# A change to a kernel

A Trainium2 kernel in raw Bass. Each change is traced through the code before it is run; then its result is given, and at the end why.

## The inputs

From the reference program:

~~~python
kernel_name = 'mk_gnn_resnorm_d2_gnn_r16_25a2c8'
~~~

The reference program's inputs, by name, type and shape:

~~~text
x: float32 [3125, 256]
src: int32 [103125]
dst: int32 [103125]
L0_gnn_Wq: float32 [256, 256]
L0_gnn_bq: float32 [256]
L0_gnn_Wk: float32 [256, 256]
L0_gnn_bk: float32 [256]
L0_gnn_Wv: float32 [256, 256]
L0_gnn_bv: float32 [256]
L0_gnn_Wp: float32 [256, 256]
L0_gnn_bp: float32 [256]
L0_gnn_ln_g: float32 [256]
L0_gnn_ln_b: float32 [256]
L0_gnn_W1: float32 [1024, 256]
L0_gnn_b1: float32 [1024]
L0_gnn_W2: float32 [256, 1024]
L0_gnn_b2: float32 [256]
L1_gnn_W_s: float32 [256, 256]
L1_gnn_W_t: float32 [256, 256]
L1_gnn_W_attn: float32 [1, 256]
L1_gnn_W_fc: float32 [256, 256]
L1_gnn_b_fc: float32 [256]
~~~

## The kernel

This version passes the check below. Parts that the changes do not touch are left out, as marked.

~~~python
from contextlib import ExitStack
import numpy as np
import concourse.bass as bass
from concourse import mybir
ALU = mybir.AluOpType
ACT = mybir.ActivationFunctionType
AX = mybir.AxisListType.X
F32 = mybir.dt.float32
BF16 = mybir.dt.bfloat16
I32 = mybir.dt.int32
I16 = mybir.dt.int16
P = 128
N_NODES = 3125
C = 256
H = 8
HD = C // H
FF = 4 * C
KC = C // P
NF = FF // P
E_DRAWN = 50000
N_EDGES = 2 * E_DRAWN + N_NODES
W = -(-N_NODES // P)
NP = W * P
FAKE = NP - 1
T = -(-N_EDGES // P)
TB = -(-T // P)
TPAD = TB * P
WN = N_NODES // W
G = 30
S = 10
THIRDS = G // S
PAIRS = G // 2
SLOTS = S // 2
FLIGHT = 5
AHEAD = 9
# ... lines 36 to 42 stand in the diff
SPAN = 2 * R
LOOKED = THIRDS * SPAN
STREAM = (R, R, R)
VISITS = 678
LOW = 512
CW = C + 2
ROW = CW + C
# ... lines 50 to 52 left out
CLIP = 10.0 * float(HD) ** 0.5
SCORE_SCALE = 1.0 / float(HD) ** 0.5
# ... lines 55 to 57 left out
assert W % NB == 0 and TPAD >= T + 2 * G and G == THIRDS * S and WN * W == N_NODES and VISITS > W * BLOCKS + 2
def build(nc, io):
    ctx = ExitStack()
    with ctx:
        def sb(name, shape, dt=F32):
            return ctx.enter_context(nc.sbuf_tensor("sb_" + name, shape, dt))
        def psum(name, shape, dt=F32):
            return ctx.enter_context(nc.psum_tensor("ps_" + name, shape, dt))
        def sem(name):
            return ctx.enter_context(nc.semaphore(name))
# ... lines 68 to 72 left out
        lo_rows = dram("lo_rows", [TPAD, P], BF16)
        x_edges = dram("x_edges", [P, TPAD * C])
        feat_rows = dram("feat_rows", [NP, C])
        dst_short = dram("dst_short", [TPAD, P], I16)
# ... lines 77 to 79 left out
        iota_b = sb("iota_b", [P, P], BF16)
# ... lines 81 to 101 left out
        lng = sb("lng", [P, KC])
        lnb = sb("lnb", [P, KC])
        attn = sb("attn", [P, C])
        attn_lo = sb("attn_lo", [P, C])
        attn_hi = sb("attn_hi", [P, C])
        eps = sb("eps", [P, 1])
        floor = sb("floor", [P, 2 * H])
# ... lines 109 to 115 stand in the diff
        x1 = ring[:]
        y_batch = wide[:, 0:NB, 0:C]
        target = wide[:, NB:2 * NB, 0:CW]
        parts = sb("parts", [P, W, 3, CW], BF16)
        visit_parts = parts[:, NB:NB + 2]
        ring_flat = ring[:].rearrange("p w c -> p (w c)")
        early = ring_flat
        dst_rows = early[:, 0:TPAD].bitcast(I32).rearrange("p (b e) -> p b e", b=TB)
        src_i = early[:, TPAD:2 * TPAD].bitcast(I32)
        dst_i = early[:, 2 * TPAD:3 * TPAD].bitcast(I32)
        src_hi = early[:, 3 * TPAD:4 * TPAD]
        tcon_at, grid = 4 * TPAD, W * TB
# ... lines 128 to 142 left out
        slots = sb("slots", [P, 2 * R * CW])
        stage = slots[:, 0:6 * 2 * C].rearrange("p (j c) -> p j c", j=6)
        idx = sb("idx", [P, G], I32)
        bits = sb("bits", [P, HALVES + 1, R, P], BF16)
        drow = bits[:, 0:HALVES].bitcast(I16)
        away = bits[:, HALVES]
        lo_t = bits[:, 0:THIRDS]
        hi_g = bits[:, THIRDS:5].rearrange("p b j e -> p (b j e)")[:, 0:THIRDS * R * 3 * W].rearrange("p (c n) -> p c n", c=THIRDS)
        dst_g = sb("dst_g", [P, G])
        ex_g = sb("ex_g", [P, LOOKED])
        onehot = sb("onehot", [P, R, P])
        prod = sb("prod", [P, 3, 2 * C])
        score = sb("score", [P, FLIGHT, 2, H])
        msg = sb("msg", [P, R, C + H])
        zbuf = wide[:, :, 0:CW]
        sums_in = wide
        dots = sb("dots", [P, 3, G])
        low_dots = sb("low_dots", [P, 2, G])
# ... lines 161 to 214 left out
        pn = psum("pn", [P, 512])
# ... lines 216 to 222 left out
        tables = sem("tables")
# ... lines 224 to 248 left out
        drow_in = [[sem(f"drow_in{L}_{h}") for h in range(HALVES)] for L in range(2)]
# ... lines 250 to 275 left out
        t_ready = sem("t_ready")
        zs = sem("zs")
        ev = sem("ev")
        ea = sem("ea")
        ep = sem("ep")
        slow_flag = sem("slow_flag")
        sv = sem("sv")
# ... lines 283 to 288 stand in the diff
        dsplit = sem("dsplit")
        sp_seen, act_seen = sem("sp_seen"), sem("act_seen")
        dve_seen = sem("dve_seen")
        feat_stored = sem("feat_stored")
        lo_set = sem("lo_set")
        lo_stored = sem("lo_stored")
        x_out = [sem(f"x_out{c}") for c in range(THIRDS)]
# ... lines 296 to 331 left out
        def visit_value(eng, field, v):
            row, top = FIELDS[field]
            return eng.value_load(vtab[0:1, bass.ds(v + row * VISITS, 1)], min_val=0, max_val=top)
        def visit_registers(eng, name, *fields):
            regs = [eng.alloc_register(f"{name}_{field}") for field in fields]
            def fetch(v):
                for field, reg in zip(fields, regs):
                    eng.reg_load(reg, vtab[0:1, bass.ds(v + FIELDS[field][0] * VISITS, 1)])
            def value():
                return [eng.snap(reg, min_val=0, max_val=FIELDS[field][1]) for field, reg in zip(fields, regs)]
            return fetch, value
        def visit_count(eng):
            return eng.value_load(vtot[0:1, 0:1], min_val=W, max_val=VISITS - 2)
        def last_visit(eng):
            return eng.value_load(vtot[0:1, 1:2], min_val=W - 1, max_val=VISITS - 2)
        def visit_before(eng):
            return eng.value_load(vtot[0:1, 2:3], min_val=W - 2, max_val=VISITS - 3)
# ... lines 349 to 352 left out
        def landed(eng, L, total, v, p):
            eng.wait_ge(gathered[p], (v + total) * 32 + 32 if L else v * 32 + 32)
        def pair(p):
            return slice(2 * (p % FLIGHT), 2 * (p % FLIGHT) + 2)
        def half(h):
            return slice(h * R, (h + 1) * R)
# ... lines 359 to 370 left out
        EARLY = (PAIRS + 1) // 2
# ... lines 372 to 401 left out
        ZS = steps(["dots", "low", "masked", "kept", "added"])
        DS = steps(["ex", "part0", "left1", "part1", "left2", "part2"])
        feats = ring
        weights = parts[:].rearrange("p w a c -> p (w a c)").bitcast(F32)[:, 0:G * P].rearrange("p (j n) -> p j n", j=G)
        late = px[:, 5, 0:C]
        tbank = [pa, pn]
# ... lines 408 to 410 left out
        spare_b = parts[:].rearrange("p w a c -> p (w a c)")
# ... lines 412 to 414 left out
        small_at = free_at + PIECE * P
        block_ends = spare[0:NBLK, small_at:small_at + 2]
        block_diag = spare[0:NBLK, small_at + 2:small_at + 2 + 2 * NBLK].rearrange("p (a k) -> p a k", a=2)
        block_at = small_at + 2 + 2 * NBLK
        block_n = spare[:, block_at:block_at + 2 * BLOCKS].rearrange("p (a k) -> p a k", a=2)
        excess = spare[:, block_at + 2 * BLOCKS:block_at + 5 * BLOCKS]
# ... lines 421 to 428 stand in the diff
        hi_ex = spare_b[:, hi_at + 2 * G * W:hi_at + 5 * G * W].rearrange("p (a n j) -> p a n j", a=3, j=G)
        ex_parts = spare_b[:, hi_at + 5 * G * W:hi_at + 5 * G * W + 3 * G].rearrange("p (a j) -> p a j", a=3)
        ex_at = -(-(hi_at + 5 * G * W + 3 * G) // 32) * 16
        ex_v, kept, left0, left1, left2 = [spare[:, ex_at + i * G:ex_at + (i + 1) * G] for i in range(5)]
        lefts = [left0, left1, left2]
        assert ex_at + 5 * G <= W * 3 * CW // 2
        GRAPH = [(src_i[:], io["src"]), (dst_i[:], io["dst"]), (dst_rows, io["dst_r"].rearrange("(b p) e -> p b e", p=P)),
                 (src_rows, io["src_r"].rearrange("(b p) e -> p b e", p=P)),
                 (block_rows, io["dst_r"][0:BLOCKS * G, :].rearrange("(k t) e -> k (t e)", t=PIECE))]
# ... lines 438 to 440 left out
        def _(sp):
# ... lines 442 to 446 left out
            with sp.Fori(0, W // NB) as it:
                sp.wait_ge(xt_used, it * NB + 1)
                sp.sem_inc(sp_seen, 1)
                for s in range(NB):
                    sp.dma_start(xt[:, s], io["xt"][bass.ds(it * NB + s, 1)].rearrange("o p k n -> p (o k) n")).then_inc(xt_in[s], 16)
# ... lines 452 to 458 left out
            total = visit_count(sp)
            def edge_pass(L):
                width = CW if L else C
                all_parts = (L + 1) * (W // NB) * 16 + 1
                def indices(tile, c):
                    sp.dma_start(idx[:, c * S:(c + 1) * S], io["src"][:, bass.ds(tile + c * S, S)]).then_inc(idx_in[L][c], 16)
                def rows(tile, h):
                    sp.dma_start(drow[:, h].rearrange("p j e -> p (j e)"),
                                 dst_short[bass.ds(tile + h * R, R), :].rearrange("j e -> (j e)").partition_broadcast(P)).then_inc(drow_in[L][h], 16)
                def node_parts(node, parity):
                    sp.dma_start(visit_parts[:, bass.ds(parity, 1), :, 0:width].rearrange("p o a c -> p (o a) c"),
                                 part_rows[bass.ds(node, P), :, 0:width]).then_inc(node_in[L], 16)
                def fetched(v, pairs):
                    for p in pairs:
                        landed(sp, L, total, v, p)
                        sp.sem_inc(sp_seen, 1)
                def features_out(v, tile, c):
# ... lines 476 to 478 left out
                    sp.dma_start(x_edges[:, bass.ds((tile + c * SPAN) * C, STREAM[c] * C)].rearrange("p (j c) -> p j c", j=STREAM[c]),
                                 proj_kept[c][:, 0:STREAM[c], CW:ROW]).then_inc(x_out[c], 16)
                def products_out(v):
# ... lines 482 to 486 left out
                    sp.dma_start(y_rows[bass.ds(node, P), :], y_stage).then_inc(y_stored, 16)
# ... lines 488 to 494 left out
                def visit(v, earlier=None):
# ... lines 496 to 498 left out
                    for h in range(HALVES):
                        sp.wait_ge(far[L], v * HALVES + h + 2)
# ... lines 501 to 520 left out
                def run():
# ... lines 522 to 532 left out
                    for c in range(THIRDS):
                        sp.wait_ge(idx_in[L][c], total * 16 + 16)
                        sp.sem_inc(sp_seen, 1)
                    for h in range(HALVES):
                        sp.wait_ge(drow_in[L][h], total * 16 + 16)
                        sp.sem_inc(sp_seen, 1)
                    sp.wait_ge(node_in[L], total * 16 + 16)
# ... lines 540 to 543 left out
            def load_inputs(it):
                sp.dma_start(xw[:], io["x"][bass.ds(it * (NB * P), NB * P), :].rearrange("(w p) c -> p w c", p=P)).then_inc(xw_in, 16)
            def load_sums(it):
                sp.dma_start(y_batch, y_rows[bass.ds(it * (NB * P), NB * P), :].rearrange("(w p) c -> p w c", p=P)).then_inc(y_in, 16)
            sp.wait_ge(tables, 2)
            sp.dma_start(y_rows[N_NODES:NP, :].unsqueeze(0),
                         zeros[:, 0:C].unsqueeze(1).broadcast_to([1, NP - N_NODES, C])).then_inc(y_clear, 16)
# ... lines 551 to 556 left out
            sp.wait_ge(y_stored, total * 16 + 1)
            sp.sem_inc(sp_seen, 1)
            load_sums(0)
            def store_rows(it):
                for s in range(NB):
# ... lines 562 to 565 left out
                    sp.dma_start(proj_rows[bass.ds(it * (NB * P) + s * P, P), 0:CW], row[:, s]).then_inc(proj_stored, 16)
                    sp.dma_start(narrow_rows[bass.ds(it * (NB * P) + s * P, P), :], row[:, s]).then_inc(proj_stored, 16)
# ... lines 568 to 572 left out
            def keep(it):
                sp.wait_ge(nv, it * NV + NVS["x1", NB - 1] + 1)
                sp.sem_inc(sp_seen, 1)
                sp.dma_start(proj_rows[bass.ds(it * (NB * P), NB * P), CW:ROW].rearrange("(s p) c -> p s c", p=P), hn[:]).then_inc(x1_in, 16)
# ... lines 577 to 595 left out
            for c in range(THIRDS):
                sp.wait_ge(x_out[c], total * 16 + 1)
                sp.sem_inc(sp_seen, 1)
            sp.wait_ge(slots_free[1], total * PAIRS + PAIRS)
            sp.sem_inc(sp_seen, 1)
            for i in range(NB):
                some = slice(i * W // NB, (i + 1) * W // NB)
                sp.dma_start(x1[:, some], proj_rows[i * W // NB * P:(i + 1) * W // NB * P, CW:ROW].rearrange("(w p) c -> p w c", p=P)).then_inc(x1_back[i], 16)
            def stream(tile, c):
                sp.dma_start(x_streamed[c][:, 0:STREAM[c], :],
                             x_edges[:, bass.ds((tile + c * SPAN) * C, STREAM[c] * C)].rearrange("p (j c) -> p j c", j=STREAM[c])).then_inc(x_in[c], 16)
            def low_rows(tile):
                sp.dma_start(lo_row, lo_rows[bass.ds(tile, LOOKED), :].rearrange("(c j) e -> c (j e)", c=THIRDS)[:, 0:R * P].partition_broadcast(P)).then_inc(lo_in, 16)
            def indices(tile, c):
                at, n = 2 * GATHERED[c][0], 2 * len(GATHERED[c])
                sp.dma_start(idx[:, at:at + n], io["src"][:, bass.ds(tile + at, n)]).then_inc(idx_in[2][c], 16)
            def features(v):
                node = visit_value(sp, "node", v)
                sp.dma_start(x1_rows, proj_rows[bass.ds(node, P), CW:ROW]).then_inc(x1_row_in, 16)
            def output_out(v):
# ... lines 616 to 620 left out
                sp.dma_start(io["out"][bass.ds(node, WN), :], out_stage[0:WN, :]).then_inc(out_stored, 16)
# ... lines 622 to 664 left out
            sp.wait_ge(lo_in, total * 16 + 16)
            sp.sem_inc(sp_seen, 1)
            for c in range(THIRDS):
                sp.wait_ge(x_in[c], total * 16)
                sp.sem_inc(sp_seen, 1)
            for c in (0, 1):
                sp.wait_ge(idx_in[2][c], total * 16)
                sp.sem_inc(sp_seen, 1)
            output_out(last_visit(sp))
            sp.wait_ge(out_stored, total * 16 + 1)
            sp.sem_inc(sp_seen, 1)
        @block.gpsimd
        def _(pool):
            pool.wait_ge(tables, 9)
# ... lines 679 to 682 left out
            total = visit_count(pool)
# ... lines 684 to 719 left out
            with pool.Fori(0, W // NB) as it:
# ... lines 721 to 728 left out
                pool.tensor_tensor(batch, batch, bp[:].unsqueeze(1).broadcast_to([P, NB, C]), ALU.add).then_inc(npl, 1)
# ... lines 730 to 733 left out
                pool.tensor_tensor(xw[:], xw[:], b2[:].unsqueeze(1).broadcast_to([P, NB, C]), ALU.add).then_inc(npl, 1)
# ... lines 735 to 750 left out
        def _(pe):
            pe.wait_ge(tables, TABLES["blocks"])
            pe.matmul(px[:, 2, 0:2 * NBLK], ones[0:NBLK, :], block_diag.rearrange("p a k -> p (a k)"), start=True, stop=True).then_inc(tab_pe, 1)
            pe.wait_ge(tables, TABLES["linked"])
            pe.matmul(pn[0:W - 1, 0:1], wf[0:1, 2, 0:W - 1], ones[0:1, 0:1], start=True, stop=True)
            pe.matmul(pn[0:W - 1, 1:2], wf[0:1, 3, 0:W - 1], ones[0:1, 0:1], start=True, stop=True).then_inc(tab_pe, 1)
            pe.wait_ge(tables, TABLES["past"])
# ... lines 758 to 761 left out
            pe.wait_ge(tables, TABLES["read"])
            pe.wait_ge(s_qkv, 16 * len(QKV))
            with pe.Fori(0, W // NB) as it:
                for s in range(NB):
# ... lines 766 to 770 left out
                    for k in range(KC):
                        mm = pe.matmul(px[:, b + 1, 0:C], xt[:, s, k, :], wqkv[:, k, 2 * C:3 * C], start=(k == 0), stop=(k == KC - 1))
                    mm.then_inc(xt_used, 1)
# ... lines 774 to 776 left out
            total = visit_count(pe)
            def expand(L, width, parity, v, p):
                if p == 0:
                    pe.wait_ge(node_in[L], v * 16 + 16)
                if p % RING == 0:
                    pe.wait_ge(hot_t[L], v * HALVES + p // RING + 2)
# ... lines 783 to 786 left out
                for i in (0, 1):
                    into = px[:, p % FLIGHT, i * C:i * C + width] if L == 0 else px[:, 2 * (p % RING) + i, 0:width]
                    for a in range(3):
                        mm = pe.matmul(into, hots_t[L][:, 2 * p + i, :], flat(visit_parts[:, bass.ds(parity, 1), a, 0:width]),
                                       start=(a == 0), stop=(a == 2))
                mm.then_inc(expd[L], 1)
            def sum_pair(v, p, earlier):
# ... lines 794 to 800 left out
                for i, j in enumerate(flight(p)):
                    mm = pe.matmul(into[:, 0:C + H], onehot[:, j, :], sums_in[:, 2 * (p % FLIGHT) + i, :], start=(p % EARLY == 0 and i == 0), stop=True,
                                   skip_group_check=True)
                mm.then_inc(summed, 1)
# ... lines 805 to 807 left out
            def sums_transposed(v):
                pe.wait_ge(nd, v * ND + NDS["agg"])
                pe.wait_ge(wp_act, v * 2 + 1)
                for c in range(KC):
                    mm = pe.transpose(pn[:, c * P:(c + 1) * P], normed[:, c * P:(c + 1) * P], ident[:])
                mm.then_inc(wp_pe, 1)
            def sums_projected(v):
                pe.wait_ge(wp_act, v * 2 + 2)
                for c in range(KC):
                    mm = pe.matmul(pn[:, C:2 * C], tr[:, 0, c, :], wp[:, c, :], start=(c == 0), stop=(c == KC - 1))
                mm.then_inc(wp_pe, 1)
# ... lines 819 to 845 left out
            sums_transposed(last_visit(pe))
            sums_projected(last_visit(pe))
            def transposed(bank, rows_s):
                for c in range(KC):
                    mm = pe.transpose(bank[:, c * P:(c + 1) * P], rows_s[:, c * P:(c + 1) * P], ident[:])
                mm.then_inc(nt, 1)
            with pe.Fori(0, W // NB) as it:
                def after_act(name, s=None):
                    pe.wait_ge(na, it * NA + NAS[name if s is None else (name, s)])
                def after_dve(name, s=None):
                    pe.wait_ge(nv, it * NV + NVS[name if s is None else (name, s)] + 1)
# ... lines 857 to 861 left out
                def mlp_in(s):
# ... lines 863 to 865 left out
                    for f in range(NF):
                        for c in range(KC):
                            mm = pe.matmul(px[:, 2 * (s % 2) + f // 4, (f % 4) * P:(f % 4 + 1) * P], w1[:, c, f * P:(f + 1) * P],
                                           tr[:, s, c, :], start=(c == 0), stop=(c == KC - 1))
                    mm.then_inc(nt, 1)
                def mlp_out(s):
# ... lines 872 to 874 left out
                    for f in range(NF):
                        mm = pe.matmul(px[:, 4 + s % 2, 0:C], hid[:, s % 2, f, :], w2[:, f, :], start=(f == 0), stop=(f == NF - 1))
                    mm.then_inc(nt, 1)
# ... lines 878 to 888 left out
                for s in range(NB):
                    after_act("x1T", s)
                    if s >= 4:
                        pe.wait_ge(ndot, it * NB + (s - 4) + 2)
                    for c in range(KC):
                        mm = pe.matmul(px[:, s % 4, :], tr[:, s, c, :], wst[:, c, :], start=(c == 0), stop=(c == KC - 1))
                    mm.then_inc(nt, 1)
# ... lines 896 to 903 stand in the diff
                pe.wait_ge(shift_set, 1)
                pe.transpose(pa[0:1, 0:P], top[:, 0:1], ident[:]).then_inc(shift_pe, 1)
            def top_spread():
                pe.wait_ge(shift_set, 2)
                pe.matmul(pa[:, P:P + 1], ones_row[:], top[0:1, 1:2], start=True, stop=True).then_inc(shift_pe, 1)
            def scored(v, earlier=None, second=False):
                parity = visit_value(pe, "parity", v)
                for p in range(PAIRS):
# ... lines 912 to 916 left out
                    if earlier is not None and p >= PAIRS - HALVES:
                        denominators(earlier, p - (PAIRS - HALVES))
            pe.wait_ge(t_ready, 1)
            pe.matmul(pn[:, 0:3 * W], zeros[:, 0:P], zeros[:, P:P + 3 * W], start=True, stop=True, skip_group_check=True)
            scored(0)
            scored(1, 0, second=True)
            with pe.Fori(0, total - 2) as u:
                scored(pe.snap(u + 2), pe.snap(u + 1))
            for g in range(HALVES):
                denominators(last_visit(pe), g)
            def sum_rows(v, p):
# ... lines 928 to 933 left out
                for i in (0, 1):
                    mm = pe.matmul(into, weights[:, 2 * p + i, :], x_slots(p)[:, i, :], start=(i == 0 and p % EARLY == 0), stop=True,
                                   skip_group_check=True)
                mm.then_inc(slots_free[2], 1)
            def look(v):
                pe.wait_ge(low_hot, v + 1)
                for c in range(THIRDS):
                    for j in range(R):
                        mm = pe.matmul(px[:, c, j * 3 * W:(j + 1) * 3 * W], lo_t[:, c, j, :], recip3.rearrange("p a w -> p (a w)"), start=True, stop=True)
                mm.then_inc(looked, 1)
# ... lines 944 to 946 left out
            def out_transposed(w):
                pe.wait_ge(gv, w * GV + GVS["agg"])
                for c in range(KC):
                    mm = pe.transpose(pn[:, c * P:(c + 1) * P], agg[:, c * P:(c + 1) * P], ident[:])
                mm.then_inc(gt, 1)
            def out_projected(w):
                pe.wait_ge(ga, w * GA + GAS["aggT"])
                for c in range(KC):
                    mm = pe.matmul(pn[:, C:2 * C], tr[:, 0, c, :], wfc[:, c, :], start=(c == 0), stop=(c == KC - 1))
                mm.then_inc(gt, 1)
# ... lines 957 to 979 left out
        def _(act):
# ... lines 981 to 987 left out
            with act.Fori(0, W // NB) as it:
                for s in range(NB):
                    act.wait_ge(kv_row_ready, it * NB + s + 1)
                    act.dma_start(kv_rows[bass.ds(it * (NB * P) + s * P, P), :], stage[:, s, :]).then_inc(kv_stored[s], 16)
                act.wait_ge(split_v, it * SPLITS + SPLITS)
                act.sem_inc(act_seen, 1)
# ... lines 994 to 998 left out
            total = visit_count(act)
# ... lines 1000 to 1003 left out
            def node_distances(L, v, h):
                act.wait_ge(drow_in[L][h], v * 16 + 16)
                act.wait_ge(expd[L], v * PAIRS + (h + 1) * RING)
                act.sem_inc(act_seen, 1)
                act.activation(hots_t[L][:, half(h), :], drow[:, h], ACT.Abs, bias=nn_tab[:, bass.ds(v, 1)]).then_inc(far[L], 1)
            def node_onehots(L, v, h):
                act.wait_ge(far[L], v * HALVES + h + 2)
                act.activation(hots_t[L][:, half(h), :], hots_t[L][:, half(h), :], ACT.Relu, bias=1.0, scale=-1.0).then_inc(hot_t[L], 1)
            def edge_distances(t0, v, p):
                act.wait_ge(hot[0], v * PAIRS + p + 1)
                act.sem_inc(act_seen, 1)
                for i, j in enumerate(flight(p)):
                    ins = act.activation(away[:, j, :], iota_w[:], ACT.Abs, bias=ndst_f[:, bass.ds(t0 + (2 * p + i), 1)])
                ins.then_inc(far_e, 1)
            def edge_onehots(v, p):
                act.wait_ge(far_e, v * PAIRS + p + 1)
                act.wait_ge(summed, v * PAIRS + p + 1 + FLIGHT - RING)
                act.activation(onehot[:, places(p), :], away[:, places(p), :], ACT.Relu, bias=1.0, scale=-1.0).then_inc(hot[0], 1)
            def exps(v, p):
                act.wait_ge(clp1, v * PAIRS + p + 1)
                act.wait_ge(summed, v * PAIRS + p + 1)
                act.activation(sums_in[:, pair(p), C:C + H], score[:, p % FLIGHT], ACT.Exp, scale=SCORE_SCALE).then_inc(exp1, 1)
            def window_nodes(v, earlier=None):
                if earlier is not None:
                    act.wait_ge(far_e, (earlier + 1) * PAIRS)
                    act.sem_inc(act_seen, 1)
                act.activation(iota_w[:], iota_n[:], ACT.Identity, bias=n_tab[:, bass.ds(v, 1)]).then_inc(iotaw_set, 1)
                act.wait_ge(iotaw_set, 1 if earlier is None else earlier + 2)
            def sums_copied(v):
                act.wait_ge(wp_pe, v * 2 + 1)
                act.copy(tr[:, 0], pn[:, 0:C].rearrange("p (k n) -> p k n", k=KC)).then_inc(wp_act, 1)
            def product_copied(v):
                act.wait_ge(y_stored, v * 16 + 1)
                act.wait_ge(wp_pe, v * 2 + 2)
                act.copy(y_stage, pn[:, C:2 * C]).then_inc(wp_act, 1)
            fetch, value = visit_registers(act, "act", "tile")
            def visits(v, earlier=None, last=False):
                t0, = value()
                for p in range(PAIRS):
                    exps(v, p)
                    if not last and p == PAIRS - 1:
                        fetch(v + 1)
                        t0, = value()
# ... lines 1047 to 1064 left out
                    if earlier is not None and p == PAIRS - 1:
                        product_copied(earlier)
            fetch(0)
            t0, = value()
# ... lines 1069 to 1072 left out
            edge_distances(t0, 0, 0)
            visits(0)
            with act.Fori(0, total - 2) as u:
                visits(act.snap(u + 1), u)
            visits(last_visit(act), visit_before(act), last=True)
            edge_onehots(last_visit(act), PAIRS - 1)
            sums_copied(last_visit(act))
            product_copied(last_visit(act))
            def after_pe(it, name, s=None):
                act.wait_ge(nt, it * NT + NTS[name if s is None else (name, s)])
            def after_dve(it, name, s=None):
                act.wait_ge(nv, it * NV + NVS[name if s is None else (name, s)] + 1)
            def first_roots(it):
                after_dve(it, "mv0", NB - 1)
                act.activation(rstd[:, 0, :], mv[:, :, 1], ACT.Sqrt, bias=eps[:, 0:1]).then_inc(na0, 1)
            def batch(it, last=False):
                for s in range(NB):
                    after_pe(it, "hT", s)
                    for c in range(KC):
                        ins = act.activation(tr[:, s, c, :], tbank[s % 2][:, c * P:(c + 1) * P], ACT.Identity, bias=lnb[:, c:c + 1], scale=lng[:, c:c + 1])
                    ins.then_inc(na, 1)
                for s in range(NB):
# ... lines 1095 to 1097 left out
                    for f in range(NF):
                        ins = act.activation(hid[:, s % 2, f, :], px[:, 2 * (s % 2) + f // 4, (f % 4) * P:(f % 4 + 1) * P], ACT.Gelu, bias=b1[:, f:f + 1])
                    ins.then_inc(na, 1)
                after_dve(it, "mv1", NB - 1)
                act.activation(rstd[:, 0, :], mv[:, :, 1], ACT.Sqrt, bias=eps[:, 0:1]).then_inc(na, 1)
# ... lines 1103 to 1106 left out
                    first_roots(it + 1)
                for s in range(NB):
                    after_pe(it, "proj", s)
                    act.wait_ge(proj_stored, it * (32 * NB) + 1)
                    act.copy(row[:, s, 0:C], px[:, s % 4, 0:C])
                    act.copy(target[:, s, 0:C], px[:, s % 4, C:2 * C]).then_inc(na, 1)
            first_roots(0)
# ... lines 1114 to 1134 stand in the diff
                act.wait_ge(gt, v * GT + GTS["aggT"])
                act.copy(tr[:, 0], pn[:, 0:C].rearrange("p (k n) -> p k n", k=KC)).then_inc(ga, 1)
                act.wait_ge(gv, v * GV + GVS["mv"])
                act.activation(rstd[:, 0, 0:1], mv[:, 0, 1:2], ACT.Sqrt, bias=eps[:, 0:1]).then_inc(ga, 1)
        @block.vector
        def _(dve):
            dve.sem_inc(qkv_out, 1)
            dve.memset(eps[:], EPS).then_inc(tables, 1)
            dve.memset(zeros[:], 0.0).then_inc(tables, 1)
# ... lines 1144 to 1150 left out
            dve.tensor_reduce(tile_lo[:], dst_rows, AX, ALU.min).then_inc(tables, 1)
            dve.tensor_reduce(tile_hi[:], dst_rows, AX, ALU.max).then_inc(tables, 1)
            dve.wait_ge(tables, 4)
            lo_b = tile_lo[:].unsqueeze(1).broadcast_to([P, W, TB])
            hi_b = tile_hi[:].unsqueeze(1).broadcast_to([P, W, TB])
            dve.tensor_tensor(hit2[:, 0], lo_b, tcon[:, 1], ALU.is_le).then_inc(tables, 1)
            dve.tensor_tensor(hit2[:, 1], hi_b, tcon[:, 0], ALU.is_ge).then_inc(tables, 1)
            dve.wait_ge(tables, 6)
            dve.tensor_tensor(hit[:], hit2[:, 0], hit2[:, 1], ALU.mult).then_inc(tables, 1)
            dve.wait_ge(tables, 7)
            dve.tensor_tensor(hit2[:], hit[:].unsqueeze(1).broadcast_to([P, 2, W, TB]), tcon[:, 2:4], ALU.mult).then_inc(tables, 1)
            dve.wait_ge(tables, 8)
            dve.tensor_reduce(span[:], hit2[:], AX, ALU.max).then_inc(tables, 1)
            dve.tensor_scalar(ndst_f[:], dst_i[:], -1.0, None, ALU.mult).then_inc(tables, 1)
            dve.tensor_copy(src_f[:], src_i[:]).then_inc(tables, 1)
            dve.wait_ge(tables, 10)
            dve.tensor_scalar(dst_i[:], src_i[:], 7, None, ALU.arith_shift_right).then_inc(tables, 1)
# ... lines 1168 to 1174 stand in the diff
            dve.memset(target[:, :, C + 1:C + 2], 1.0).then_inc(tables, 1)
            dve.tensor_copy(src_hib[:], src_hi[:]).then_inc(tables, 1)
            dve.tensor_copy(iota_b[:], iota[:]).then_inc(tables, 1)
            n = 20
            def link(ins):
                nonlocal n
                n += 1
                ins.then_inc(tables, 1)
                dve.wait_ge(tables, n)
# ... lines 1184 to 1191 left out
            link(dve.tensor_scalar(block_n[:, 0], block_n[:, 0], float(N_NODES - WN), None, ALU.min))
            link(dve.tensor_scalar(block_n[:, 1], block_n[:, 1], float(N_NODES - 1), None, ALU.min))
            link(dve.tensor_tensor(excess[:, 0:BLOCKS], block_n[:, 1], block_n[:, 0], ALU.subtract))
            link(dve.tensor_tensor(excess[:, BLOCKS:2 * BLOCKS - 1], block_n[:, 0, 1:BLOCKS], block_n[:, 0, 0:BLOCKS - 1], ALU.subtract))
            link(dve.tensor_tensor(excess[:, 2 * BLOCKS:3 * BLOCKS - 1], block_n[:, 0, 0:BLOCKS - 1], block_n[:, 0, 1:BLOCKS], ALU.subtract))
            link(dve.tensor_scalar(excess[:, 2 * BLOCKS - 1:2 * BLOCKS], block_n[:, 0, 0:1], float(WN - 1), None, ALU.add))
            link(dve.tensor_scalar(excess[:, 3 * BLOCKS - 1:3 * BLOCKS], block_n[:, 0, BLOCKS - 1:BLOCKS], -1.0, float(N_NODES - WN), ALU.mult, ALU.add))
            link(dve.tensor_scalar(excess[:, 0:2 * BLOCKS], excess[:, 0:2 * BLOCKS], -float(WN - 1), None, ALU.add))
# ... lines 1200 to 1204 left out
            link(dve.tensor_scalar(wf[:, 0], start, -1.0, float(TPAD), ALU.mult, ALU.add))
            link(dve.tensor_scalar(wf[:, 0], wf[:, 0], float(T - 1), None, ALU.min))
            link(dve.tensor_tensor(wf[:, 1], end, wf[:, 0], ALU.subtract))
            link(dve.tensor_scalar(wf[:, 1], wf[:, 1], float(G - 1), float(G), ALU.add, ALU.max))
            link(dve.tensor_scalar(wf[:, 1], wf[:, 1], 1.0 / G, -0.5 + 0.5 / G, ALU.mult, ALU.add))
# ... lines 1210 to 1213 left out
            link(dve.tensor_scalar(wf[:, 4, 0:1], by_block[0:1, 0:1], float(BLOCKS), None, ALU.mult))
# ... lines 1215 to 1218 left out
            link(dve.tensor_scalar(wf[:, 3], wf[:, 1], -float(G), None, ALU.mult))
            link(dve.tensor_tensor(wf[:, 3], wf[:, 3], wf[:, 0], ALU.subtract))
# ... lines 1221 to 1223 left out
            link(dve.tensor_copy(cols[0:W - 1, :], pn[0:W - 1, 0:2]))
# ... lines 1225 to 1245 left out
            def split(rows, width, base, stored):
                dve.wait_ge(part_out, stored * 16 + 1)
                dve.sem_inc(dve_seen, 1)
                for a in range(3):
                    dve.tensor_copy(parts[:, 0:NB, a, 0:width], rows).then_inc(split_v, 1)
                    dve.wait_ge(split_v, base + (2 * a + 1))
                    if a < 2:
                        dve.tensor_tensor(rows, rows, parts[:, 0:NB, a, 0:width], ALU.subtract).then_inc(split_v, 1)
# ... lines 1254 to 1267 left out
            dve.scalar_tensor_tensor(out=moved[:, 1:VISITS], in0=n_tab[:, 0:VISITS - 1], scalar=lanes[:, 0:1], in1=n_tab[:, 1:VISITS],
                                     op0=ALU.add, op1=ALU.subtract).then_inc(moved_set, 1)
            dve.wait_ge(moved_set, 1)
            dve.sem_inc(q_ready, 1)
            total = visit_count(dve)
# ... lines 1273 to 1280 left out
            dve.sem_inc(dpe, HALVES)
# ... lines 1282 to 1304 left out
            def finish(v, step):
                if step == "acc":
# ... lines 1307 to 1309 left out
                    dve.tensor_scalar(shift_hot[:], iota[:], moved[:, bass.ds(v + 1, 1)], None, ALU.is_equal).then_inc(nd, 1)
                if step == "den0":
                    dve.wait_ge(nd, v * ND + NDS["acc"])
                    dve.tensor_scalar(den[:, 0], agg[:, C:C + H], 0.0, None, ALU.is_equal).then_inc(nd, 1)
# ... lines 1314 to 1319 left out
                if step == "agg":
                    dve.wait_ge(nd, v * ND + NDS["den2"])
                    dve.tensor_tensor(normed.rearrange("p (h d) -> p h d", h=H), agg[:, 0:C].rearrange("p (h d) -> p h d", h=H),
                                      den[:, 2].unsqueeze(2).broadcast_to([P, H, HD]), ALU.mult).then_inc(nd, 1)
# ... lines 1324 to 1353 left out
            def at(it, name, s=None):
                return it * NV + NVS[name if s is None else (name, s)] + 1
            def statistics(it, rows, n):
# ... lines 1357 to 1360 left out
                for s in range(NB):
                    dve.wait_ge(nv, at(it, f"st{n}", s))
                    dve.sem_inc(dve_seen, 1)
# ... lines 1364 to 1370 left out
            def first_norm(it):
# ... lines 1372 to 1374 left out
                for s in range(NB):
                    dve.tensor_scalar(h0[:, s], rows[s], mv[:, s, 0:1], rstd[:, 1, s:s + 1], ALU.subtract, ALU.mult).then_inc(nv, 1)
            def batch(it, last=False):
# ... lines 1378 to 1383 left out
                for s in range(NB):
                    dve.tensor_scalar(hn[:, s], xs[:, s], mv[:, s, 0:1], rstd[:, 1, s:s + 1], ALU.subtract, ALU.mult).then_inc(nv, 1)
# ... lines 1386 to 1394 left out
                                             accum_out=target[:, s, C:C + 1]).then_inc(ndot, 1)
                    dve.wait_ge(ndot, it * NB + s + 2)
                split(target, CW, (W // NB + it) * SPLITS + 1, W // NB + it)
            first_norm(0)
            with dve.Fori(0, W // NB - 1) as it:
                batch(it)
            batch(W // NB - 1, last=True)
# ... lines 1402 to 1408 stand in the diff
                def done(name):
                    dve.wait_ge(dsplit, v * len(DS) + DS[name])
                if step == "high":
                    t0 = visit_value(dve, "tile", v)
                    dve.tensor_tensor(hi_hot, iota_j, src_hib[:, bass.ds(t0, G)].unsqueeze(1).broadcast_to([P, W, G]), ALU.is_equal).then_inc(dh, 1)
                if step == "ex":
                    dve.wait_ge(den_ex, v + 1)
                    dve.tensor_tensor(left0, ex_v, kept, ALU.mult).then_inc(dsplit, 1)
                if step in ("part0", "part1", "part2"):
                    a = int(step[-1])
                    done(f"left{a}" if a else "ex")
                    dve.tensor_copy(ex_parts[:, a], lefts[a]).then_inc(dsplit, 1)
                if step in ("left1", "left2"):
# ... lines 1422 to 1433 stand in the diff
                    dve.wait_ge(dh, v + 1)
# ... lines 1435 to 1442 stand in the diff
                    dve.wait_ge(expd[1], v * PAIRS + p + 1 + PAIRS)
                    landed(dve, 1, total, v, p)
                    dve.tensor_tensor(zbuf[:, pair(p), 0:C], px[:, places(p), 0:C], proj_slots(p)[:, :, 0:C], ALU.add)
                    dve.tensor_tensor(low_dots[:, :, 2 * p:2 * p + 2].rearrange("p c j -> p j c"), px[:, places(p), C:CW],
                                      proj_slots(p)[:, :, C:CW], ALU.add).then_inc(slots_free[1], 1)
                def attend(p):
                    dve.wait_ge(slots_free[1], v * PAIRS + p + 1 + PAIRS)
                    for i in (0, 1):
                        ins = dve.scalar_tensor_tensor(out=prod[:, p % 3, i * C:i * C + C], in0=zbuf[:, 2 * (p % FLIGHT) + i, 0:C], scalar=0.0, in1=attn_hi[:],
                                                       op0=ALU.max, op1=ALU.mult, accum_out=dots[:, 0, 2 * p + i:2 * p + i + 1])
                    if p == PAIRS - 1:
                        ins.then_inc(zs, 1)
                rows(0)
                for p in range(PAIRS):
# ... lines 1457 to 1465 left out
                    if earlier is not None:
                        for step in WEIGHED.get(p, []):
                            weighed(earlier, step)
# ... lines 1469 to 1472 left out
                dve.wait_ge(zs, at("low"))
# ... lines 1474 to 1476 left out
                if earlier is None:
                    dve.tensor_reduce(top[:, 0:1], dots[:, 2], AX, ALU.max).then_inc(shift_set, 1)
                some = e_all[:, bass.ds(t0, G)]
                dve.tensor_tensor(some, some, dots[:, 2], ALU.add).then_inc(zs, 1)
                dve.wait_ge(zs, at("added"))
                dve.sem_inc(dve_seen, 1)
            scored(0)
            scored(1, 0, second=True)
            with dve.Fori(0, total - 2) as u:
                scored(dve.snap(u + 2), dve.snap(u + 1))
            for c in range(THIRDS):
# ... lines 1488 to 1494 stand in the diff
            dve.tensor_reduce(dots[:, 0, 0:1], e_all[:, 0:T], AX, ALU.min).then_inc(sv, 1)
            dve.wait_ge(sv, 2)
            dve.tensor_scalar(rng[:, 1:2], dots[:, 0, 0:1], -1.0, None, ALU.mult).then_inc(ev, 1)
            dve.wait_ge(dpe, total * HALVES + HALVES)
            dve.sem_inc(dve_seen, 1)
            dve.tensor_reduce(dsum[:], pn[:, 0:3 * W].rearrange("p (a w) -> p w a", a=3), AX, ALU.add).then_inc(fv, 1)
# ... lines 1501 to 1511 left out
            with dve.If_ne(slow, 0):
                dve.memset(count, 0.0).then_inc(sv, 1)
                dve.memset(m_edge, 0.0).then_inc(sv, 1)
                with dve.Fori(0, NP) as node:
                    dve.wait_ge(sv, node * 4 + 4)
                    dve.tensor_scalar(pen, src_f[:, 0:T], count, -FAR, ALU.not_equal, ALU.mult).then_inc(sv, 1)
# ... lines 1518 to 1520 left out
                    dve.tensor_reduce(node_max[:, bass.ds(node, 1)], masked, AX, ALU.max).then_inc(sv, 1)
# ... lines 1522 to 1527 left out
                with dve.Fori(0, NP) as node:
                    dve.wait_ge(sv, node * 3 + NP * 4 + 5)
                    dve.tensor_scalar(pen, src_f[:, 0:T], count, node_max_all[:, bass.ds(node, 1)], ALU.is_equal, ALU.mult).then_inc(sv, 1)
# ... lines 1531 to 1535 left out
                dve.tensor_tensor(e_all[:, 0:T], e_all[:, 0:T], m_edge, ALU.subtract).then_inc(sv, 1)
# ... lines 1537 to 1541 left out
                with dve.Fori(0, NP) as node:
                    dve.wait_ge(sv, node * 4 + NP * 7 + 8)
                    dve.tensor_scalar(pen, src_f[:, 0:T], count, None, ALU.is_equal).then_inc(sv, 1)
# ... lines 1545 to 1547 left out
                    dve.tensor_reduce(node_max[:, bass.ds(node, 1)], masked, AX, ALU.add).then_inc(sv, 1)
# ... lines 1549 to 1554 left out
                dve.tensor_tensor(by_lane, by_lane, ident[:].unsqueeze(1).broadcast_to([P, W, P]), ALU.mult).then_inc(sv, 1)
# ... lines 1556 to 1559 left out
            dve.tensor_scalar(denom[:, 0], dsum[:], 0.0, None, ALU.is_equal).then_inc(fv, 1)
# ... lines 1561 to 1566 left out
            for a in range(3):
                dve.tensor_copy(recip3[:, a], left).then_inc(fv, 1)
                dve.wait_ge(fv, FVS[f"recip{a}"])
                if a < 2:
                    dve.tensor_tensor(recip_rest[:, a], left, recip3[:, a], ALU.subtract).then_inc(fv, 1)
# ... lines 1572 to 1574 left out
            dve.tensor_copy(hi_iota, iota_b[:, 0:W].unsqueeze(1).broadcast_to([P, 3, W])).then_inc(fv, 1)
            dve.wait_ge(fv, FVS["hi"])
            dve.wait_ge(ea, 1)
            def low_onehots(v):
                dve.wait_ge(lo_in, v * 16 + 16)
                dve.tensor_scalar(lo_t.rearrange("p c j e -> p c (j e)"), lo_row, lane, None, ALU.is_equal).then_inc(low_hot, 1)
            def high_onehots(v):
                t0 = dve.value_load(vtab[0:1, bass.ds(v, 1)], min_val=0, max_val=T - 1)
                high = src_hib[:, bass.ds(t0, LOOKED)].rearrange("p (c j) -> p c j", c=THIRDS)[:, :, 0:R]
                for c in range(THIRDS):
                    ins = dve.tensor_tensor(hi_g[:, c].rearrange("p (j n) -> p j n", j=R),
                                            hi_iota.rearrange("p a w -> p (a w)").unsqueeze(1).broadcast_to([P, R, 3 * W]),
                                            high[:, c].unsqueeze(2).broadcast_to([P, R, 3 * W]), ALU.is_equal)
                ins.then_inc(hi_set, 1)
            def reciprocals(v):
                dve.wait_ge(hi_set, v + 1)
                dve.sem_inc(dve_seen, 1)
                dve.wait_ge(looked, v + 1)
                dve.tensor_tensor(px[:, 0:THIRDS, 0:R * 3 * W], px[:, 0:THIRDS, 0:R * 3 * W], hi_g, ALU.mult).then_inc(picked, 1)
                dve.wait_ge(picked, v + 1)
                dve.tensor_reduce(found, px[:, 0:THIRDS, 0:R * 3 * W].rearrange("p c (j n) -> p c j n", j=R), AX, ALU.add).then_inc(found_set, 1)
# ... lines 1596 to 1600 left out
            def output(v):
# ... lines 1602 to 1604 left out
                dve.tensor_tensor(sums_out, pn[:, C:2 * C], bfc[:], ALU.add).then_inc(gv, 1)
                dve.wait_ge(gv, at("y0"))
                dve.sem_inc(dve_seen, 1)
# ... lines 1608 to 1612 left out
                dve.sem_inc(dve_seen, 1)
# ... lines 1614 to 1617 left out
                dve.sem_inc(dve_seen, 1)
                dve.wait_ge(out_stored, v * 16 + 1)
                dve.tensor_scalar(out_stage, sums_out, mv[:, 0, 0:1], rstd[:, 1, 0:1], ALU.subtract, ALU.mult).then_inc(gv, 1)
            def sums(v, earlier=None):
                t0 = visit_value(dve, "tile", v)
                ex = e_all[:, bass.ds(t0, LOOKED)].rearrange("p (c j) -> p c j", c=THIRDS)
                exs = ex_g[:].rearrange("p (c j) -> p c j", c=THIRDS)
                dve.tensor_scalar(shift_hot[:], iota[:], moved[:, bass.ds(v, 1)], None, ALU.is_equal).then_inc(dgs, 1)
                dve.tensor_scalar(dst_g[:], ndst_f[:, bass.ds(t0, G)], -1.0, n_tab[:, bass.ds(v, 1)], ALU.mult, ALU.subtract).then_inc(dgs, 1)
                dve.tensor_copy(exs[:, 0:2, R:SPAN], ex[:, 0:2, R:SPAN]).then_inc(dgs, 1)
                dve.wait_ge(found_set, v + 1)
                dve.tensor_tensor(exs[:, :, 0:R], ex[:, :, 0:R], found, ALU.mult).then_inc(dgs, 1)
                dve.wait_ge(dgs, v * len(DGS) + len(DGS))
                def weighted(pairs):
                    for p in pairs:
                        for j in (2 * p, 2 * p + 1):
                            ins = dve.tensor_scalar(weights[:, j, :], iota_n[:], dst_g[:, j:j + 1], ex_g[:, j:j + 1], ALU.is_equal, ALU.mult)
                        ins.then_inc(hot[1], 1)
# ... lines 1636 to 1652 left out
            for i in range(NB):
                some = slice(i * W // NB, (i + 1) * W // NB)
                dve.wait_ge(x1_back[i], 16)
                dve.tensor_tensor(feats[:, some, :], x1[:, some, :], denom[:, 2, some].unsqueeze(2).broadcast_to([P, W // NB, C]), ALU.mult).then_inc(fv, 1)
# ... lines 1657 to 1717 left out
~~~

## The check

Each version is built for the chip and then run in the instruction-level simulator with its race detector on. The run must end, and the outputs must be finite and agree with the reference within bounds. A version can fail by a data race, a semaphore race, a deadlock, NaN or inf, wrong values, a read of memory that it has not written, or a refusal by the build. The simulator fills memory that was never written with NaN and refuses most reads of bytes that still belong to an earlier tile.

## Change 1, to the kernel above

~~~diff
--- before.py
+++ after.py
@@ -36,7 +36,6 @@
 RING = 3
 R = 2 * RING
 HALVES = G // R
-LOWS = 4
 BLOCKS = -(-T // G)
 PARTS = 3
 PIECE = G // PARTS
@@ -109,7 +108,7 @@
         ndst_f = sb("ndst_f", [P, TPAD])
         src_f = sb("src_f", [P, TPAD])
         src_hib = sb("src_hib", [P, TPAD], BF16)
-        src_lob = sb("src_lob", [P, TPAD], BF16)
+        src_lon = sb("src_lon", [P, TPAD])
         e_all = sb("e_all", [P, TPAD])
         ring = sb("ring", [P, W, C])
         wide = sb("wide", [P, 2 * NB, C + H])
@@ -283,6 +282,8 @@
         slow_max = sem("slow_max")
         slow_all = sem("slow_all")
         dv = sem("dv")
+        lo_far = sem("lo_far")
+        lo_hots = sem("lo_hots")
         dh = sem("dh")
         dpe = sem("dpe")
         fv = sem("fv")
@@ -421,8 +422,8 @@
         worst = spare[:, block_at + 5 * BLOCKS:block_at + 5 * BLOCKS + 1]
         by_block = spare[:, block_at + 5 * BLOCKS + 1:block_at + 5 * BLOCKS + 3]
         den_at = kv_at + G * P // 2 + 16
-        lo_hot = spare_b[:, 2 * den_at:2 * den_at + G * P].rearrange("p (n j) -> p n j", j=G)
-        low_iota = spare_b[:, 0:G * P].rearrange("p (n j) -> p n j", j=G)
+        lo_hot = spare_b[:, 2 * den_at:2 * den_at + G * P].rearrange("p (j n) -> p j n", j=G)
+        lo_away = spare_b[:, 0:G * P].rearrange("p (j n) -> p j n", j=G)
         hi_at = 2 * den_at + G * P
         hi_hot = spare_b[:, hi_at:hi_at + G * W].rearrange("p (n j) -> p n j", j=G)
         iota_j = spare_b[:, hi_at + G * W:hi_at + 2 * G * W].rearrange("p (n j) -> p n j", j=G)
@@ -896,8 +897,9 @@
             def denominators(v, g):
                 if g == 0:
                     pe.wait_ge(dv, v + 1)
+                pe.wait_ge(lo_hots, v * HALVES + g + 1 + HALVES)
                 for j in range(g * R, (g + 1) * R):
-                    mm = pe.matmul(pn[:, 0:3 * W], lo_hot[:, :, j], hi_ex[:, :, :, j].rearrange("p a n -> p (a n)"),
+                    mm = pe.matmul(pn[:, 0:3 * W], lo_hot[:, j, :], hi_ex[:, :, :, j].rearrange("p a n -> p (a n)"),
                                    start=False, stop=True, skip_group_check=True)
                 mm.then_inc(dpe, 1)
             def top_transposed():
@@ -1114,21 +1116,47 @@
             with act.Fori(0, W // NB - 1) as it:
                 batch(it)
             batch(W // NB - 1, last=True)
-            def node_half(v):
+            def low_onehots(t0, v, h):
+                act.wait_ge(lo_hots, v * HALVES + h + 1)
+                act.sem_inc(act_seen, 1)
+                for j in range(h * R, (h + 1) * R):
+                    ins = act.activation(lo_away[:, j, :], iota_b[:], ACT.Abs, bias=src_lon[:, bass.ds(t0 + j, 1)])
+                ins.then_inc(lo_far, 1)
+                act.wait_ge(lo_far, v * HALVES + h + 1)
+                act.sem_inc(act_seen, 1)
+                act.wait_ge(dpe, v * HALVES + h + 1)
+                act.activation(lo_hot[:, half(h), :], lo_away[:, half(h), :], ACT.Relu, bias=1.0, scale=-1.0).then_inc(lo_hots, 1)
+            fetch_low, value_low = visit_registers(act, "act_low", "tile")
+            def node_half(v, earlier=None):
+                if earlier is not None:
+                    fetch_low(earlier)
+                    t0, = value_low()
                 for h in range(HALVES):
+                    if earlier is not None:
+                        low_onehots(t0, earlier, h)
                     node_distances(1, v, h)
                     if h:
                         node_onehots(1, v, h - 1)
                 node_onehots(1, v, HALVES - 1)
+            def low_half(v):
+                fetch_low(v)
+                t0, = value_low()
+                for h in range(HALVES):
+                    low_onehots(t0, v, h)
             def score_exps(v):
                 act.wait_ge(zs, v * len(ZS) + ZS["masked"])
                 act.wait_ge(shift_set, 3)
                 act.activation(ex_v, dots[:, 2], ACT.Exp, bias=shift[:, 0:1]).then_inc(den_ex, 1)
+            act.sem_inc(lo_hots, HALVES)
             node_half(0)
-            with act.Fori(0, total - 1) as u:
-                node_half(act.snap(u + 1))
-                score_exps(u)
+            node_half(1)
+            score_exps(0)
+            with act.Fori(0, total - 2) as u:
+                node_half(act.snap(u + 2), u)
+                score_exps(act.snap(u + 1))
+            low_half(visit_before(act))
             score_exps(last_visit(act))
+            low_half(last_visit(act))
             act.wait_ge(ev, 5)
             act.activation(e_all[:], e_all[:], ACT.Exp, bias=shift[:, 0:1]).then_inc(ea, 1)
             with act.Fori(0, total) as v:
@@ -1168,7 +1196,7 @@
             dve.wait_ge(tables, 12)
             dve.tensor_copy(src_hi[:], dst_i[:]).then_inc(tables, 1)
             dve.wait_ge(tables, 13)
-            dve.scalar_tensor_tensor(out=src_lob[:], in0=src_hi[:], scalar=float(-P), in1=src_f[:], op0=ALU.mult, op1=ALU.add).then_inc(tables, 1)
+            dve.scalar_tensor_tensor(out=src_lon[:], in0=src_hi[:], scalar=float(P), in1=src_f[:], op0=ALU.mult, op1=ALU.subtract).then_inc(tables, 1)
             dve.tensor_scalar(attn_lo[:], attn[:], SLOPE, None, ALU.mult).then_inc(tables, 1)
             dve.tensor_scalar(attn_hi[:], attn[:], 1.0 - SLOPE, None, ALU.mult).then_inc(tables, 1)
             dve.memset(e_all[:], 0.0).then_inc(tables, 1)
@@ -1402,7 +1430,6 @@
             dve.wait_ge(na, (W // NB) * NA)
             dve.sem_inc(t_ready, 1)
             dve.wait_ge(part_out, 2 * (W // NB) * 16 + 1)
-            dve.tensor_copy(low_iota, iota_b[:].unsqueeze(2).broadcast_to([P, P, G]))
             dve.tensor_copy(iota_j, iota_b[:, 0:W].unsqueeze(2).broadcast_to([P, W, G])).then_inc(fv, 1)
             dve.wait_ge(fv, FVS["iota"])
             def weighed(v, step):
@@ -1422,12 +1449,6 @@
                     a = int(step[-1])
                     done(f"part{a - 1}")
                     dve.tensor_tensor(lefts[a], lefts[a - 1], ex_parts[:, a - 1], ALU.subtract).then_inc(dsplit, 1)
-                if step.startswith("low"):
-                    some = slice(int(step[-1]) * P // LOWS, (int(step[-1]) + 1) * P // LOWS)
-                    t0 = visit_value(dve, "tile", v)
-                    dve.wait_ge(dpe, v * HALVES + HALVES)
-                    dve.tensor_tensor(lo_hot[:, some], low_iota[:, some],
-                                      src_lob[:, bass.ds(t0, G)].unsqueeze(1).broadcast_to([P, P // LOWS, G]), ALU.is_equal)
                 if step in ("spread0", "spread1", "spread2"):
                     a = int(step[-1])
                     done(f"part{a}")
@@ -1435,8 +1456,7 @@
                     ins = dve.tensor_tensor(hi_ex[:, a], hi_hot, ex_parts[:, a].unsqueeze(1).broadcast_to([P, W, G]), ALU.mult)
                     if a == 2:
                         ins.then_inc(dv, 1)
-            WEIGHED = {0: ["low0"], 1: ["low1"], 2: ["high"], 3: ["ex", "low2"], 4: ["part0"], 5: ["spread0", "left1"], 6: ["part1", "low3"],
-                       7: ["left2", "spread1"], 8: ["part2"], 9: ["spread2"]}
+            WEIGHED = {2: ["high"], 3: ["ex"], 4: ["part0"], 5: ["spread0", "left1"], 6: ["part1"], 7: ["spread1", "left2"], 8: ["part2"], 9: ["spread2"]}
             def scored(v, earlier=None, second=False):
                 t0 = visit_value(dve, "tile", v)
                 def rows(p):
@@ -1488,7 +1508,7 @@
                 dve.wait_ge(x_out[c], total * 16 + 1)
                 dve.sem_inc(dve_seen, 1)
             last = last_visit(dve)
-            for step in ("low0", "low1", "low2", "low3", "high", "ex", "part0", "spread0", "left1", "part1", "spread1", "left2", "part2", "spread2"):
+            for step in ("high", "ex", "part0", "spread0", "left1", "part1", "spread1", "left2", "part2", "spread2"):
                 weighed(last, step)
             dve.memset(e_all[:, T:TPAD], -FAR).then_inc(sv, 1)
             dve.tensor_reduce(rng[:, 0:1], e_all[:, 0:T], AX, ALU.max).then_inc(ev, 1)
~~~

### Trace

1. Hunks in order.
 - `LOWS` goes.
 - `src_lob` (BF16) becomes `src_lon` (F32, [P, TPAD]).
 - Semaphores `lo_far` and `lo_hots` are new.
 - `lo_hot` becomes (j n), and `low_iota` becomes `lo_away` at the same bytes of `parts`.
 - PE `denominators` waits on `lo_hots` and reads `lo_hot[:, j, :]`.
 - ACT gains `low_onehots` and `low_half`, a `tile` register, and a loop peeled to `total - 2`.
 - The DVE table op now yields `src_hi * P - src_f`.
 - DVE loses the `low_iota` copy and the `low*` steps with their `dve.wait_ge(dpe, v * HALVES + HALVES)`, in `WEIGHED` and in the final list.

2. Constants: R = 6, HALVES = 5, PAIRS = 15, T = 806, TPAD = 896. `src_lon` grows by 1792 bytes per partition. The total cannot be formed from the printed lines.

3. Are the values right? `src_lon` = 128·hi − src = −lo. `Abs` with this bias on `iota_b` gives |n − lo|, at most 127 and exact in bf16. `Relu` with scale −1 and bias 1 gives 1 only at n = lo. The bias is a [P, 1] F32 SBUF operand, which ACTIVATE takes. Column t0 + 29 is at most 834, below 896. The PE operand `lo_hot[:, j, :]` is a [P, P] bf16 slice, and the output still accumulates in `pn`. Values hold. The table op still increments `tables` once, and the removed `low_iota` copy had no increment, so the later counts stand.

4. Does `lo_away` hit live bytes? It spans bf16 elements 0 to 3840 of `parts`. `visit_parts` starts at NB·3·258. NB is defined in a left-out line; W = 25 must be divisible by NB and the code handles `s >= 4`, so NB is at least 5 and the start is at least 3870. They are disjoint. The earlier DMA reads of `parts[:, 0:NB]` finish before DVE passes `part_out`. DVE later increments `zs`, and ACT passes `score_exps(0)` on `zs` before its first `low_onehots`. That same chain covers `src_lon`.

5. `lo_hots` counts. ACT adds 5 first. At v = 0, h = 0 the wait is for 1 and the value is 5. After (v−1, h) the count is 5v + h + 1, exactly the wait of (v, h), so the previous `Relu` has read `lo_away`. PE needs 5v + g + 6, the count after `Relu` (v, g). `lo_far` after (v, h) is 5v + h + 1, as waited. `dpe` starts at 5 by `dve.sem_inc(dpe, HALVES)`; the wait for 5v + h + 1 means `denominators(v-1, h)` has completed, so `Relu` overwrites a consumed half. These close.

6. Deadlock? In loop trip u, ACT interleaves `low_onehots(u, h)` with `node_distances(1, u+2, h)`, which needs PE to have expanded visit u+1 up to pair 3h + 2. PE asks for half g of visit u at pair 10 + g of visit u+1. Half g needs expansion only up to pair 3g − 1: 2, 5, 8 and 11 for g = 1 to 4, all earlier than 11 to 14. The `dpe` wait refers to visit u−1, consumed during PE visit u. `score_exps(u)` precedes that trip, so `den_ex` arrives before DVE's `ex`. At the end, `low_half(visit_before)` feeds PE's last `scored`, then `score_exps(last)` and `low_half(last)` feed the trailing `denominators`. No cycle appears.

7. What else did the removed DVE wait guard? The wait `dpe >= 5v + 5`, in `low0`, stood first in each `weighed` sequence. DVE also writes `hi_ex[:, a]` in `spread0..2`, and PE reads all of `hi_ex[:, :, :, j]` in `denominators`. A spread for v must follow `denominators(v-1, 4)`. The spread step now keeps `done(f"part{a}")` and `dve.wait_ge(dh, v + 1)`, both DVE's own progress.

8. Does another chain order it inside the loop? `weighed(v)` runs in DVE `scored(v+1)`, with `spread0` at p = 5. There, `rows(0)` has waited `expd[1]` for pair 0 of visit v+1. PE issues that expand after `denominators(v-1, 4)` of the preceding `scored(v)`, and the Trainium skill's TensorE page says matmuls start and complete in program order. So in the loop the write follows the read. PE lines 912 to 916 are left out; this assumes the expand is issued in its own visit.

9. Does the same chain hold for the last visit, L = total − 1? After `scored(L, L-1)`, DVE runs `weighed(last, step)` directly. There is no visit L+1 whose `expd` could be waited on. The last `expd` DVE waits for is at most (L, 14). `denominators(L-1, 4)` also belongs to p = 14, and `if earlier is not None and p >= PAIRS - HALVES` stands last in that trip, normally after the expand. Its completion is therefore not implied.

10. Could `den_ex` supply the order? `ex` waits `den_ex >= L + 1`, from `score_exps(last)`. Before it, ACT ran `low_half(total - 2)`, whose strongest PE wait is `dpe >= (total-2)*5 + 5`: `denominators(total-3, 4)`, one visit too early. The wait on `denominators(L-1, h)` sits in `low_half(last)`, after `score_exps(last)`, and does not feed DVE's spread. `dv` runs DVE to PE only, and `x_out` counts feature stores, with no printed tie to `dpe`. DVE's own wait for `total * HALVES + HALVES` comes after the spreads.

11. So with `total` = 100: DVE's `spread0` for visit 99 writes `hi_ex[:, 0]`, while PE's six matmuls of `denominators(98, 4)` read it. PE is released by the `Relu` of (98, 4), DVE by the exp that follows on ACT; the two branches then run independently. In time PE probably finishes first, so values may come out right, but nothing orders the pair.

12. Later reuse: `weights` overwrites `lo_away` after DVE waits for the final `dpe`, which follows PE's wait on the last `lo_hots`. That closes.

13. Weighing: values, counts and progress hold. The standing fault is the lost `dpe` guard on `hi_ex` at the final `weighed(last, ...)`. An unseen DVE wait in the left-out lines of `scored` could still supply it, but no printed line does. The forecast is a data race between DVE's write and PE's read of `hi_ex`.

Verdict before the run: it fails with a data race (chance of passing: 22 in 100).

### Result

The version failed with a data race.

~~~text
RaceCondition: Single-core race (core 0)
WRITE(sb_parts) without proper synchronization with prior op READ(sb_parts) which is PE instruction #7439, but this WRITE is only synchronized with PE instructions through #7438.
Prior Instruction I-3970 :  PE Matmult wait:S[lo_hots]>=R[PE_tmp_3967] out=[dt.float32@ps_pn_set:[[512, 128], [1, 75]]] in=[dt.bfloat16@sb_parts_set+14676:[[19350, 128], [30, 75]], dt.bfloat16@sb_parts_set+12384:[[19350, 128], [1, 128]]] start_tensor_calc=False stop_tensor_calc=True tile_size=(128, 128) tile_position=(0, 0) 
Current Instruction I-8977 : DVE TensorTensor wait:S[dh]>=R[DVE_tmp_8963] out=[dt.bfloat16@sb_parts_set+14652:[[19350, 128], [1, 750]]] in=[dt.bfloat16@sb_parts_set+13152:[[19350, 128], [1, 750]], dt.bfloat16@sb_parts_set+16902:[[19350, 128], [0, 25], [1, 30]]] op=AluOpType.mult 
~~~

## Trying a fix

Steps 7 to 11 found this fault: PE #7439 (I-3970), first matmul of `denominators` half 4, reads `hi_ex` at `sb_parts` 14676; DVE I-8977, `spread0`, writes from 14652, ordered only through #7438. The lost `dpe` wait belongs in `high`, which precedes every spread in both schedules.

~~~diff
--- before.py
+++ after.py
@@ -1438,4 +1438,5 @@
                 if step == "high":
                     t0 = visit_value(dve, "tile", v)
+                    dve.wait_ge(dpe, v * HALVES + HALVES)
                     dve.tensor_tensor(hi_hot, iota_j, src_hib[:, bass.ds(t0, G)].unsqueeze(1).broadcast_to([P, W, G]), ALU.is_equal).then_inc(dh, 1)
                 if step == "ex":
~~~

With the initial 5, `dpe` reaches 5v + 5 exactly when `denominators(v-1, 4)` has completed, so every spread of v follows its reads. Later `dpe` increments follow the counted ones on PE. The last visit's wait needs only `low_half(visit_before(act))`, which ACT runs before `score_exps(last)`, so no cycle appears. The remaining risk is another race in the left-out lines that this one hid; it looks small against a count that closes. Chance of passing: 88 in 100.

The patched version passed the check.

The run confirms that the restored wait is enough for the check, though the patched version was not run on a chip. It cures the fault. At the tail it gives up overlap of `high`, `ex` and `part0` with `denominators(L-1, 4)`, which touches none of what they write; by the code a wait just before `spread0` would also do, though that was not run. The forecast's "needs only" is false: the PE also needs `pe.wait_ge(dv, v + 1)`, which DVE's spreads of visit L-1 supply.

## Why change 1 failed

An overwrite must be ordered, by a wait or a chain of waits, after the other engine's completed read; the rule comes from the code and the message. Before the change, `low0` ran `dve.wait_ge(dpe, v * HALVES + HALVES)` ahead of every spread. The Trainium skill's architecture page calls unsynchronised concurrent access to the same memory a real hazard, so a chip is exposed too, though the timing may hide it (not run).

The trace in hindsight. Steps 7 to 11 decided it, and their count holds: `low_half(visit_before(act))` ends at a wait for 5(total−2)+5, which is `denominators(total-3, 4)`, one visit short. Step 8 rested on left-out PE lines for where the expand is issued, and no run tested that alone. Step 13's doubt about an unseen DVE wait is settled: none ordered the reported pair. That the reported race lies in the tail and not in the loop is only likely, since the message names no visit and the patched version adds the wait in both places. The neighbouring numbers #7438 and #7439 fit step 9, where DVE's last `expd` wait ends just before `denominators(L-1, 4)`. Step 11's guess that values may come out right was not tested.

To carry over. When work moves to another engine, list every later buffer that a removed step's wait also guarded, here `hi_ex`, and check the peeled last pass separately, where the loop's indirect ordering may be missing.
